# A change to a kernel

A Trainium2 kernel in raw Bass. Each change is traced through the code before it is run; then its result is given, and at the end why.

## The inputs

From the reference program:

~~~python
kernel_name = 'mk_hybrid_d1_jaxref_r4_156df9'
~~~

The reference program's inputs, by name, type and shape:

~~~text
L0_attn_a_x: float32 [2, 2048, 256]
L0_attn_a_Wq: float32 [16, 256, 16]
L0_attn_a_Wk: float32 [16, 256, 16]
L0_attn_a_Wv: float32 [16, 256, 16]
L0_attn_b_in_proj_w: float32 [8, 1024, 256]
L0_attn_b_conv_w: float32 [8, 512, 1, 4]
L0_attn_b_conv_b: float32 [8, 512]
L0_attn_b_out_proj_w: float32 [8, 256, 512]
L0_attn_b_router_w1: float32 [128, 256]
L0_attn_b_router_w2: float32 [8, 128]
L0_ffn_weight: float32 [256, 256]
~~~

## The kernel

This version passes the check below. Parts that the changes do not touch are left out, as marked.

~~~python
from contextlib import ExitStack
import numpy as np
import concourse.bass as bass
from concourse import mybir
F32 = mybir.dt.float32
F32R = mybir.dt.float32r
BF16 = mybir.dt.bfloat16
ALU = mybir.AluOpType
ACT = mybir.ActivationFunctionType
AX = mybir.AxisListType
P = 128
BATCH, SEQ, EMB = 2, 2048, 256
TOK = BATCH * SEQ
TILES = TOK // P
SBLK = TOK // 512
KC = EMB // P
HEADS, DH = 16, 16
# ... lines 18 to 23 left out
EPS = 1e-5
# ... lines 25 to 31 left out
def steps(eng, n):
    yield 0
    with eng.Fori(1, n) as i:
        yield i
def first(i):
    return isinstance(i, int) and i == 0
class Chain:
    def __init__(self, eng, sem, base=0):
        self.eng, self.sem, self.base, self.n = eng, sem, base, 0
    def __call__(self, ins):
# ... lines 42 to 203 stand in the diff
    for kb, (b, q) in enumerate(blocks):
        units = 4 * (q + 1)
        nb, nq = blocks[(kb + 1) % len(blocks)]
        maxes = [("max", nb, nq, qt, pair, ch) for qt in range(4) for pair in range(GRP // 2) for ch in range(nq + 1)]
        slots = GRP * units
        done = 0
        for u in range(units):
            for h in range(GRP):
# ... lines 212 to 224 left out
def phase_attention(nc, env, qk_parts, max_rows):
    with ExitStack() as ctx:
        def sb(name, shape, dt=F32):
            return ctx.enter_context(nc.sbuf_tensor("at_" + name, shape, dt))
        sem = env["sem"]
        ident, identb, mask_q, mask_k = env["ident"], env["identb"], env["mask_q"], env["mask_k"]
        res, v_all = env["res"], env["v_all"]
# ... lines 232 to 259 left out
        o_copied, turned, turn_chain = sem("at_o_copied"), sem("at_turned"), sem("at_turn_chain")
# ... lines 261 to 263 left out
        with nc.Block() as block:
            @block.sync
            def _(sp):
# ... lines 267 to 284 left out
            def _(pool):
                for b in range(BATCH):
                    pool.memset(vb[b][:, :, :, DH:], 1.0).then_inc(v_ones, 1)
                for g in steps(pool, NGRP):
                    for b in range(BATCH):
                        if not first(g):
                            pool.wait_ge(valued, item_end(b, g))
                        for t in range(KTILES):
                            ins = pool.tensor_copy(vb[b][:, t, :, 0:DH], v_all[:, b * KTILES + t, bass.ts(g, GRP), :])
                        ins.then_inc(v_copied[b], 1)
            @block.tensor
            def _(pe):
# ... lines 297 to 323 left out
                with pe.Fori(0, NGRP) as g:
                    s = m = v = n_lift = n_turn = 0
                    for step in order:
# ... lines 327 to 364 left out
                        else:
# ... lines 366 to 369 left out
                            ins.then_inc(turned, 1)
                            n_turn += 1
            @block.scalar
            def _(act):
                with act.Fori(0, NGRP) as g:
                    s = v = n = 0
                    for kind, b, q, u, h in [o for o in order if o[0] in ("score", "value")]:
# ... lines 377 to 385 left out
                        else:
                            v += 1
                            if u == 4 * q + 3:
                                act.wait_ge(valued, g * n_value + v)
                                if n:
                                    act.wait_ge(turned, g * n_block + n)
                                act.activation(o_t[:], ps_o[:], ACT.Copy).then_inc(o_copied, 1)
                                n += 1
            @block.vector
            def _(dve):
                def max_step(step, m, base):
                    _, b, q, qt, pair, ch = step
# ... lines 398 to 401 left out
                def lift(b, q, count, chain_base, max_base):
# ... lines 403 to 408 left out
                    dve.tensor_tensor(nm3[:, :, 2], nm_r[:], nm3[:, :, 1], ALU.subtract).then_inc(nm_ready, 1)
# ... lines 410 to 417 left out
                with dve.Fori(0, NGRP) as g:
                    m = n_lift = n_turn = 0
                    for step in order:
# ... lines 421 to 428 left out
                        elif kind == "turn":
                            dve.wait_ge(turned, g * n_block + n_turn + 1)
# ... lines 431 to 437 left out
                            link(dve.tensor_tensor(r, r, gain[:].rearrange("p t h d -> p t (h d)"), ALU.add))
                            n_turn += 1
def transposed_block(res, s):
    return res[:, bass.ts(s, 4), :].rearrange("p t d -> p (t d)").rearrange("p (c q) -> p c q", c=KC)
def phase_ffn(nc, env, name, w_t, untranspose, out=None):
    with ExitStack() as ctx:
        def sb(n, shape, dt=F32):
            return ctx.enter_context(nc.sbuf_tensor(f"{name}_{n}", shape, dt))
        def ps(n, shape):
# ... lines 447 to 472 stand in the diff
                sp.dma_start(w_raw[:], w_t.rearrange("(c p) n -> p c n", p=P)).then_inc(loaded, 16)
# ... lines 474 to 496 stand in the diff
                link(dve.tensor_scalar(nhalf[:], scale[:], -0.5, None, ALU.mult))
# ... lines 498 to 525 stand in the diff
                    for s in range(SBLK):
                        if s:
                            pe.wait_ge(joined, s)
                        for t in range(4):
                            for c in range(KC):
# ... lines 531 to 556 stand in the diff
            return ctx.enter_context(nc.sbuf_tensor("rt_" + n, shape, dt))
        def ps(n, shape):
            return ctx.enter_context(nc.psum_tensor("rt_" + n, shape, F32))
# ... lines 560 to 572 stand in the diff
        cand = sb("cand", [P, TILES, EXPERTS])
        pick1 = sb("pick1", [P, TILES, EXPERTS])
# ... lines 575 to 592 stand in the diff
                sp.dma_start(w1_raw[:], w1_t.rearrange("(c p) n -> p c n", p=P)).then_inc(loaded, 16)
                sp.dma_start(w2[:], w2_t).then_inc(loaded, 16)
                sp.wait_ge(comb_copied, 1)
                for half in range(2):
                    dst = comb_t[half * 16:(half + 1) * 16].rearrange("a e t -> (a e) t")
                    sp.dma_start(dst, comb_tt[:, half]).then_inc(stored, 16)
                sp.wait_ge(stored, 32)
            @block.gpsimd
# ... lines 601 to 638 stand in the diff
                def pick(out, top):
                    link(dve.tensor_reduce(top[:], lg[:], AX.X, ALU.max))
                    link(dve.tensor_tensor(out[:], lg[:], wide(top), ALU.not_equal))
                    link(dve.scalar_tensor_tensor(out=out[:], in0=out[:], scalar=float(EXPERTS), in1=idx[:],
                                                  op0=ALU.mult, op1=ALU.add))
                    link(dve.tensor_reduce(m2[:], out[:], AX.X, ALU.min))
                    link(dve.tensor_tensor(out[:], out[:], wide(m2), ALU.is_equal))
                link(dve.tensor_copy(lg[:], ps_l[:]))
                link(dve.tensor_reduce(m1[:], lg[:], AX.X, ALU.max))
                dve.tensor_tensor(cand[:], lg[:], wide(m1), ALU.subtract).then_inc(shifted, 1)
                dve.wait_ge(shifted, 1)
                pick(pick1, m1)
                link(dve.scalar_tensor_tensor(out=lg[:], in0=pick1[:], scalar=NEG, in1=lg[:],
                                              op0=ALU.mult, op1=ALU.add))
                pick(pick2, m1)
                link(dve.tensor_tensor(pick1[:], pick1[:], pick2[:], ALU.add))
                dve.wait_ge(exp_done, 1)
                link(dve.tensor_tensor(ex[:], ex[:], pick1[:], ALU.mult))
                link(dve.tensor_reduce(m1[:], ex[:], AX.X, ALU.add))
                link(dve.reciprocal(m2[:], m1[:]))
# ... lines 659 to 707 stand in the diff
            return ctx.enter_context(nc.sbuf_tensor("mx_" + n, shape, dt))
        def ps(n, shape):
            return ctx.enter_context(nc.psum_tensor("mx_" + n, shape, F32))
        def sem(n):
            return env["sem"]("mx_" + n)
        res, ht_hi, ht_lo = env["res"], env["ht_hi"], env["ht_lo"]
        WIN, WOUT = KC * 2 * INNER, CCH * EMB
# ... lines 715 to 717 left out
        w_raw = sb("w_raw", [P, WIN + WOUT])
        w_hi = sb("w_hi", [P, 2, WIN + WOUT], F32R)
        w_lo = sb("w_lo", [P, 2, WIN + WOUT], F32R)
# ... lines 721 to 730 left out
        part = sb("part", [P, KC, 512])
# ... lines 732 to 740 left out
        w_hi_done, w_lo_done, hist_zero = sem("w_hi"), sem("w_lo"), sem("hist_zero")
        x_made, z_made, o_made = sem("x_made"), sem("z_made"), sem("o_made")
        x_copied, gated, silu_done, hi_done = sem("x_copied"), sem("gated"), sem("silu"), sem("hi")
        tap, mul_done, lo_done = sem("tap"), sem("mul"), sem("lo")
        hist_done, weighted, added = sem("hist"), sem("weighted"), sem("added")
# ... lines 746 to 754 left out
        with nc.Block() as block:
            @block.sync
            def _(sp):
                sp.dma_start(cw[:], conv_w).then_inc(c_loaded, 16)
                sp.dma_start(cb[:], conv_b).then_inc(c_loaded, 16)
                sp.dma_start(keep[:], keep_hist).then_inc(c_loaded, 16)
                def load_weights(e):
                    sp.dma_start(w_raw[:, 0:WIN].rearrange("p (c n) -> p c n", c=KC),
                                 win_t[bass.ds(e, 1)].rearrange("a (c p) n -> p (a c) n", p=P)).then_inc(w_loaded, 16)
                    sp.dma_start(w_raw[:, WIN:].rearrange("p (c n) -> p c n", c=CCH),
                                 wout_t[bass.ds(e, 1)].rearrange("a (c p) n -> p (a c) n", p=P)).then_inc(w_loaded, 16)
                def turn(pair, last):
                    for par, e, s, j, n, prev in walk(sp, pair):
                        if isinstance(s, int) and s == 0:
                            sp.wait_ge(w_lo_done, (e + 1) * CCH)
                            load_weights(EXPERTS - 1 if last and par else e + 1)
                        sp.wait_ge(weighted, n + 1)
                        src = comb_t[bass.ds(s * 4, 4), bass.ds(e, 1), :].rearrange("a e t -> e a t")
                        sp.dma_start(comb[:, j].rearrange("p (a t) -> p a t", a=4), src.to_broadcast([P, 4, P]))\
                          .then_inc(comb_loaded[j], 16)
                load_weights(0)
                with sp.Fori(0, EXPERTS // 2 - 1) as pair:
                    turn(pair, False)
                turn(EXPERTS // 2 - 1, True)
            @block.tensor
            def _(pe):
                pe.sem_inc(o_made, ACT_BUFS)
                def gated_in(par, e, s, j, n, c):
# ... lines 783 to 786 left out
                    for out, made, freed, col in ((ps_x, x_made, x_copied, INNER), (ps_z, z_made, gated, 0)):
                        pe.wait_ge(freed, k + 1)
                        i = 0
                        for kc in range(KC):
                            hi, lo = (w_in(w, par, kc, col + c * P) for w in (w_hi, w_lo))
# ... lines 792 to 920 left out
                def low(n, c):
                    k = n * CCH + c
                    pool.wait_ge(hi_done, k + 1)
                    pool.tensor_tensor(act_lo[:, c], act_x[:, c % 2], act_hi[:, c].bitcast(F32), ALU.subtract)\
                        .then_inc(lo_done, 1)
# ... lines 926 to 949 left out
def transformer(nc, x, wq_t, wk_t, wv_t, win_t, conv_w, conv_b, wout_t, w1_t, w2_t, wf_t,
                identity, identity_b, mask_q, mask_k, max_rows, ones, keep_hist, out):
    qk_parts = nc.dram_tensor("qk_parts", [2, 3, EMB, TOK], BF16, kind="Internal").ap()
    comb_t = nc.dram_tensor("comb_t", [TILES, EXPERTS, P], F32, kind="Internal").ap()
    with ExitStack() as ctx:
        def keep(name, shape, dt=F32):
            return ctx.enter_context(nc.sbuf_tensor("sb_" + name, shape, dt))
        env = {"sem": lambda name: ctx.enter_context(nc.semaphore(name))}
        consts = {"ident": (identity, F32, P), "ones": (ones, F32, P), "identb": (identity_b, BF16, P),
                  "mask_q": (mask_q, BF16, P), "mask_k": (mask_k, BF16, P)}
        for name, (_, dt, n) in consts.items():
            env[name] = keep(name, [P, n], dt)
        env["res"] = keep("res", [P, TILES, EMB])
        env["const_loaded"], env["const_dmas"] = env["sem"]("const_loaded"), len(consts)
        with nc.Block() as block:
            @block.sync
            def _(sp):
                for name, (src, _, _) in consts.items():
                    sp.dma_start(env[name][:], src).then_inc(env["const_loaded"], 16)
                sp.wait_ge(env["const_loaded"], len(consts) * 16)
        with ExitStack() as attention:
            env["v_all"] = attention.enter_context(nc.sbuf_tensor("v_all", [P, TILES, HEADS, DH], F32))
# ... lines 972 to 975 left out
            env["ht_hi"] = mixture.enter_context(nc.sbuf_tensor("ht_hi", [P, KC, TOK], F32R))
            env["ht_lo"] = mixture.enter_context(nc.sbuf_tensor("ht_lo", [P, KC, TOK], F32R))
# ... lines 978 to 1013 left out
~~~

## The check

Each version is built for the chip and then run in the instruction-level simulator with its race detector on. The run must end, and the outputs must be finite and agree with the reference within bounds. A version can fail by a data race, a semaphore race, a deadlock, NaN or inf, wrong values, a read of memory that it has not written, or a refusal by the build. The simulator fills memory that was never written with NaN and refuses most reads of bytes that still belong to an earlier tile.

## Change 1, to the kernel above

~~~diff
--- before.py
+++ after.py
@@ -42,162 +42,223 @@
         ins.then_inc(self.sem, 1)
         self.n += 1
         self.eng.wait_ge(self.sem, self.base + self.n)
-def layernorm_stats(dve, x, work, link, var_ready, sqrt_done, k):
-    stats, mean, ve, rstd, tmp = work["stats"], work["mean"], work["ve"], work["rstd"], work["tmp"]
-    with dve.Fori(0, TILES) as i:
-        dve.bn_stats(stats[:, i, :], x[:, i, :]).then_inc(work["stats_sem"], 1)
-    dve.wait_ge(work["stats_sem"], TILES * (k + 1))
-    even, odd = stats[:, :, 1], stats[:, :, 4]
-    link(dve.tensor_tensor(mean[:], even, odd, ALU.add))
-    link(dve.tensor_scalar(mean[:], mean[:], 0.5, None, ALU.mult))
-    link(dve.tensor_tensor(tmp[:], even, odd, ALU.subtract))
-    link(dve.scalar_tensor_tensor(out=tmp[:], in0=tmp[:], scalar=0.25, in1=tmp[:], op0=ALU.mult, op1=ALU.mult))
-    link(dve.tensor_tensor(ve[:], stats[:, :, 2], stats[:, :, 5], ALU.add))
-    link(dve.scalar_tensor_tensor(out=ve[:], in0=ve[:], scalar=1.0 / EMB, in1=tmp[:], op0=ALU.mult, op1=ALU.add))
-    link(dve.tensor_scalar(ve[:], ve[:], EPS, None, ALU.add))
-    dve.tensor_copy(rstd[:], ve[:]).then_inc(var_ready, 1)
-    dve.wait_ge(sqrt_done, k + 1)
-    link(dve.reciprocal(rstd[:], work["root"][:]))
-    link(dve.tensor_tensor(tmp[:], rstd[:], rstd[:], ALU.mult))
-    link(dve.tensor_tensor(tmp[:], tmp[:], ve[:], ALU.mult))
-    link(dve.tensor_scalar(tmp[:], tmp[:], -0.5, 1.5, ALU.mult, ALU.add))
-    link(dve.tensor_tensor(rstd[:], rstd[:], tmp[:], ALU.mult))
-def layernorm_root(act, work, var_ready, sqrt_done, k):
-    act.wait_ge(var_ready, k + 1)
-    act.activation(work["root"][:], work["rstd"][:], ACT.Sqrt).then_inc(sqrt_done, 1)
-def layernorm_buffers(sb, sem, name):
-    w = {"stats": sb(name + "_stats", [P, TILES, 6])}
-    for n in ("mean", "ve", "rstd", "tmp", "root"):
-        w[n] = sb(f"{name}_{n}", [P, TILES])
-    w["stats_sem"] = sem(name + "_stats_sem")
-    return w
+def pipeline(eng, step):
+    with eng.Fori(0, SBLK // 2 - 1) as h:
+        for j in range(2):
+            step(h * 2 + j, j, True, False)
+    step(SBLK - 2, 0, False, False)
+    step(SBLK - 1, 1, False, True)
+class Norm:
+    def __init__(self, env, name, sb, ps, used=None, per=1, outputs=None):
+        sem = env["sem"]
+        self.used, self.per = used, per
+        self.env, self.res, self.outputs = env, env["res"], outputs
+        self.stats = sb("stats", [P, 2, 4, 6])
+        self.mean, self.var, self.tmp = (sb(n, [P, 2, 4]) for n in ("mean", "var", "tmp"))
+        self.rstd, self.root, self.sq, self.scaled = (sb(n, [P, 2, 4]) for n in ("rstd", "root", "sq", "scaled"))
+        self.eps, self.nhalf, self.threehalf, self.power = (sb("n_" + n, [P, 4]) for n in ("eps", "nhalf", "threehalf", "power"))
+        self.xn = sb("xn", [P, 2, 4, EMB])
+        if outputs is None:
+            self.xt_hi = sb("xt_hi", [P, 2, KC, 512], F32R)
+            self.xt_lo = sb("xt_lo", [P, 2, KC, 512], F32R)
+        self.ps_t = ps("ps_t", [P, KC, 512])
+        for n in ("var_chain", "var_ready", "root_chain", "root_done", "normed", "transposed", "high_done",
+                  "low_done", "set"):
+            setattr(self, n + "_s", sem(f"{name}_{n}"))
+    def hi(self, i, j):
+        return self.xt_hi[:, j] if self.outputs is None else self.outputs[0][:, :, bass.ds(i * 512, 512)]
+    def lo(self, i, j):
+        return self.xt_lo[:, j] if self.outputs is None else self.outputs[1][:, :, bass.ds(i * 512, 512)]
+    def constants(self, pool):
+        for buf, value in ((self.eps, EPS), (self.nhalf, -0.5), (self.threehalf, 1.5), (self.power, -0.5)):
+            pool.memset(buf[:], value).then_inc(self.set_s, 1)
+        pool.wait_ge(self.set_s, 4)
+    def root_of(self, pool, i, j):
+        link = Chain(pool, self.root_chain_s, i * 6)
+        y, sq, sc = self.root[:, j], self.sq[:, j], self.scaled[:, j]
+        pool.wait_ge(self.var_ready_s, i + 1)
+        link(pool.tensor_tensor(sc, self.var[:, j], self.eps[:], ALU.add))
+        link(pool.tensor_tensor(y, sc, self.power[:], ALU.pow))
+        link(pool.tensor_tensor(sq, y, y, ALU.mult))
+        link(pool.tensor_tensor(sq, sq, sc, ALU.mult))
+        link(pool.tensor_tensor(sq, sq, self.nhalf[:], ALU.mult))
+        link(pool.tensor_tensor(sq, sq, self.threehalf[:], ALU.add))
+        pool.tensor_tensor(self.rstd[:, j], y, sq, ALU.mult).then_inc(self.root_done_s, 1)
+    def norm(self, dve, i, j):
+        link = Chain(dve, self.var_chain_s, i * 6)
+        st = self.stats[:, j]
+        for t in range(4):
+            ins = dve.bn_stats(st[:, t], self.res[:, i * 4 + t, :])
+        link(ins)
+        even, odd = st[:, :, 1], st[:, :, 4]
+        mean, var, tmp = self.mean[:, j], self.var[:, j], self.tmp[:, j]
+        link(dve.tensor_tensor(mean, even, odd, ALU.add))
+        link(dve.tensor_scalar(mean, mean, 0.5, None, ALU.mult))
+        link(dve.tensor_tensor(tmp, even, odd, ALU.subtract))
+        link(dve.scalar_tensor_tensor(out=tmp, in0=tmp, scalar=0.25, in1=tmp, op0=ALU.mult, op1=ALU.mult))
+        link(dve.tensor_tensor(var, st[:, :, 2], st[:, :, 5], ALU.add))
+        dve.scalar_tensor_tensor(out=var, in0=var, scalar=1.0 / EMB, in1=tmp, op0=ALU.mult, op1=ALU.add)\
+           .then_inc(self.var_ready_s, 1)
+    def apply(self, dve, i, j):
+        dve.wait_ge(self.root_done_s, i + 1)
+        dve.wait_ge(self.transposed_s, i + 1)
+        for t in range(4):
+            ins = dve.tensor_scalar(self.xn[:, j, t], self.res[:, i * 4 + t, :], self.mean[:, j, t:t + 1],
+                                    self.rstd[:, j, t:t + 1], ALU.subtract, ALU.mult)
+        ins.then_inc(self.normed_s, 1)
+    def turn(self, pe, i, j):
+        pe.wait_ge(self.normed_s, i + 1)
+        pe.wait_ge(self.low_done_s, i + 1)
+        for c in range(KC):
+            for t in range(4):
+                ins = pe.transpose(self.ps_t[:, c, t * P:(t + 1) * P], self.xn[:, j, t, c * P:(c + 1) * P],
+                                   self.env["ident"][:])
+        ins.then_inc(self.transposed_s, 1)
+    def high(self, act, i, j):
+        act.wait_ge(self.transposed_s, i + 1 + 2)
+        if self.used is not None:
+            act.wait_ge(self.used, (i + 1) * self.per)
+        act.activation(self.hi(i, j), self.ps_t[:], ACT.Copy).then_inc(self.high_done_s, 1)
+    def low(self, dve, i, j):
+        dve.wait_ge(self.high_done_s, i + 1)
+        dve.tensor_tensor(self.lo(i, j), self.ps_t[:], self.hi(i, j).bitcast(F32), ALU.subtract)\
+           .then_inc(self.low_done_s, 1)
+    def wait_parts(self, pe, i):
+        pe.wait_ge(self.low_done_s, i + 1 + 1)
 def phase_project(nc, env, x, wq_t, wk_t, wv_t, qk_parts):
     with ExitStack() as ctx:
         def sb(name, shape, dt=F32):
             return ctx.enter_context(nc.sbuf_tensor("pj_" + name, shape, dt))
-        sem = env["sem"]
-        ident = env["ident"]
+        def ps(name, shape):
+            return ctx.enter_context(nc.psum_tensor("pj_" + name, shape, F32))
+        def sem(name):
+            return env["sem"]("pj_" + name)
         res, v_all = env["res"], env["v_all"]
-        ln = layernorm_buffers(sb, sem, "ln1")
         w_raw = sb("w_raw", [P, 3, KC, EMB])
         w_hi = sb("w_hi", [P, 3, KC, EMB], F32R)
         w_lo = sb("w_lo", [P, 3, KC, EMB], F32R)
-        xn = sb("xn", [P, 4, EMB])
-        xt_hi = sb("xt_hi", [P, KC, 512], F32R)
-        xt_lo = sb("xt_lo", [P, KC, 512], F32R)
-        part = sb("part", [P, 4, 3, 512], BF16)
+        part = sb("part", [P, 2, 4, 3, 512], BF16)
         rest = sb("rest", [P, 4, 512])
-        ps_t = ctx.enter_context(nc.psum_tensor("pj_ps_t", [P, KC, 512], F32))
-        ps_p = ctx.enter_context(nc.psum_tensor("pj_ps_p", [P, 6, 512], F32))
-        loaded_x, loaded_w, loaded_c = sem("pj_loaded_x"), sem("pj_loaded_w"), env["const_loaded"]
-        var_ready, sqrt_done = sem("pj_var"), sem("pj_sqrt")
-        w_hi_done, w_lo_done = sem("pj_w_hi"), sem("pj_w_lo")
-        normed, transposed = sem("pj_normed"), sem("pj_transposed")
-        hi_done, lo_done, projected = sem("pj_hi"), sem("pj_lo"), sem("pj_projected")
-        first_done, rest_done, mid_done, low_done = sem("pj_first"), sem("pj_rest"), sem("pj_mid"), sem("pj_low")
-        v_done, stored, chain = sem("pj_v_done"), sem("pj_stored"), sem("pj_chain")
+        ps_p = ps("ps_p", [P, 6, 512])
+        loaded_x, loaded_w, loaded_c = sem("loaded_x"), sem("loaded_w"), env["const_loaded"]
+        w_hi_done, w_lo_done = sem("w_hi"), sem("w_lo")
+        projected, first_done, rest_done, mid_done, low_done = (
+            sem("projected"), sem("first"), sem("rest"), sem("mid"), sem("low"))
+        norm = Norm(env, "pj_n", sb, ps, projected, 6)
+        v_done, stored = sem("v_done"), [sem("stored0"), sem("stored1")]
         with nc.Block() as block:
             @block.sync
             def _(sp):
+                for j in range(2):
+                    sp.sem_inc(stored[j], 64)
                 xv = x.rearrange("b (n p) d -> p (b n) d", p=P)
-                sp.dma_start(res[:, 0:TILES // 2, :], xv[:, 0:TILES // 2, :]).then_inc(loaded_x, 16)
-                sp.dma_start(res[:, TILES // 2:, :], xv[:, TILES // 2:, :]).then_inc(loaded_x, 16)
-                for j, w in enumerate((wq_t, wk_t, wv_t)):
-                    sp.dma_start(w_raw[:, j], w.rearrange("(c p) n -> p c n", p=P)).then_inc(loaded_w, 16)
-                for s in steps(sp, SBLK):
+                for s in range(SBLK):
+                    sp.dma_start(res[:, 4 * s:4 * s + 4, :], xv[:, 4 * s:4 * s + 4, :]).then_inc(loaded_x, 16)
+                    if s < 3:
+                        w = (wq_t, wk_t, wv_t)[s]
+                        sp.dma_start(w_raw[:, s], w.rearrange("(c p) n -> p c n", p=P)).then_inc(loaded_w, 16)
+                def step(i, p, more, last):
                     for j in range(4):
-                        sp.wait_ge(first_done, s * 4 + j + 1)
-                        sp.wait_ge(mid_done, s * 4 + j + 1)
-                        sp.wait_ge(low_done, s * 4 + j + 1)
-                        dst = qk_parts[j // 2, :, (j % 2) * P:(j % 2 + 1) * P, bass.ts(s, 512)]
-                        sp.dma_start(dst.rearrange("a p t -> p a t"), part[:, j]).then_inc(stored, 16)
-                sp.wait_ge(stored, SBLK * 4 * 16)
+                        dst = qk_parts[j // 2, :, (j % 2) * P:(j % 2 + 1) * P, bass.ds(i * 512, 512)]
+                        sp.wait_ge(mid_done, i * 4 + j + 1)
+                        sp.wait_ge(low_done, i * 4 + j + 1 + 4)
+                        sp.dma_start(dst.rearrange("a p t -> p a t"), part[:, p, j]).then_inc(stored[p], 16)
+                pipeline(sp, step)
+                for j in range(2):
+                    sp.wait_ge(stored[j], (SBLK // 2 + 1) * 64)
             @block.scalar
             def _(act):
+                act.sem_inc(v_done, 2)
                 act.wait_ge(loaded_w, 48)
                 act.activation(w_hi[:], w_raw[:], ACT.Copy).then_inc(w_hi_done, 1)
-                layernorm_root(act, ln, var_ready, sqrt_done, 0)
-                for s in steps(act, SBLK):
-                    act.wait_ge(transposed, s + 1)
-                    if not first(s):
-                        act.wait_ge(projected, s * 6)
-                    act.activation(xt_hi[:], ps_t[:], ACT.Copy).then_inc(hi_done, 1)
+                norm.high(act, 0, 0)
+                def step(i, p, more, last):
+                    if not last:
+                        norm.high(act, i + 1, 1 - p)
+                    act.wait_ge(stored[p], (i - p) * 32 + 64)
                     for j in range(4):
-                        act.wait_ge(projected, s * 6 + j + 1)
-                        if not first(s):
-                            act.wait_ge(stored, (s * 4) * 16)
-                        act.activation(part[:, j, 0], ps_p[:, j], ACT.Copy).then_inc(first_done, 1)
+                        act.wait_ge(projected, i * 6 + j + 1 + 12)
+                        act.activation(part[:, p, j, 0], ps_p[:, j], ACT.Copy).then_inc(first_done, 1)
+                    for j in range(2):
+                        act.wait_ge(projected, i * 6 + j + 5 + 12)
+                        act.activation(v_all[:, bass.ds(i * 4 + 2 * j, 2), :, :].rearrange("p a h d -> p (a h d)"),
+                                       ps_p[:, 4 + j], ACT.Copy).then_inc(v_done, 1)
                     for j in range(4):
-                        act.wait_ge(rest_done, s * 4 + j + 1)
-                        act.activation(part[:, j, 1], rest[:, j], ACT.Copy).then_inc(mid_done, 1)
-                    for j in range(2):
-                        act.wait_ge(projected, s * 6 + 5 + j)
-                        act.activation(v_all[:, bass.ds(s * 4 + 2 * j, 2), :, :].rearrange("p a h d -> p (a h d)"),
-                                       ps_p[:, 4 + j], ACT.Copy).then_inc(v_done, 1)
+                        act.wait_ge(rest_done, i * 4 + j + 1 + 4)
+                        act.activation(part[:, p, j, 1], rest[:, j], ACT.Copy).then_inc(mid_done, 1)
+                pipeline(act, step)
             @block.gpsimd
             def _(pool):
-                for s in steps(pool, SBLK):
+                pool.sem_inc(low_done, 4)
+                norm.constants(pool)
+                norm.root_of(pool, 0, 0)
+                norm.root_of(pool, 1, 1)
+                def step(i, p, more, last):
+                    if more:
+                        norm.root_of(pool, i + 2, p)
                     for j in range(4):
-                        pool.wait_ge(mid_done, s * 4 + j + 1)
-                        pool.tensor_tensor(part[:, j, 2], rest[:, j], part[:, j, 1], ALU.subtract).then_inc(low_done, 1)
+                        pool.wait_ge(mid_done, i * 4 + j + 1)
+                        pool.tensor_tensor(part[:, p, j, 2], rest[:, j], part[:, p, j, 1], ALU.subtract)\
+                            .then_inc(low_done, 1)
+                pipeline(pool, step)
             @block.vector
             def _(dve):
-                link = Chain(dve, chain)
-                dve.wait_ge(loaded_x, 32)
+                dve.sem_inc(rest_done, 4)
+                for i in range(2):
+                    dve.wait_ge(loaded_x, 16 * (i + 1))
+                    norm.norm(dve, i, i)
+                    norm.apply(dve, i, i)
                 dve.wait_ge(w_hi_done, 1)
                 dve.tensor_tensor(w_lo[:], w_raw[:], w_hi[:].bitcast(F32), ALU.subtract).then_inc(w_lo_done, 1)
-                layernorm_stats(dve, res, ln, link, var_ready, sqrt_done, 0)
-                for s in steps(dve, SBLK):
-                    if not first(s):
-                        dve.wait_ge(transposed, s)
-                    for t in range(4):
-                        i = s * 4 + t
-                        ins = dve.tensor_scalar(xn[:, t], res[:, i, :], ln["mean"][:, bass.ds(i, 1)],
-                                                ln["rstd"][:, bass.ds(i, 1)], ALU.subtract, ALU.mult)
-                    ins.then_inc(normed, 1)
-                    dve.wait_ge(hi_done, s + 1)
-                    dve.tensor_tensor(xt_lo[:], ps_t[:], xt_hi[:].bitcast(F32), ALU.subtract).then_inc(lo_done, 1)
+                norm.low(dve, 0, 0)
+                dve.wait_ge(loaded_x, 16 * SBLK)
+                def step(i, p, more, last):
+                    if not last:
+                        norm.low(dve, i + 1, 1 - p)
+                    if more:
+                        norm.norm(dve, i + 2, p)
                     for j in range(4):
-                        dve.wait_ge(first_done, s * 4 + j + 1)
-                        if not first(s):
-                            dve.wait_ge(low_done, s * 4 - 3 + j)
-                        dve.tensor_tensor(rest[:, j], ps_p[:, j], part[:, j, 0], ALU.subtract).then_inc(rest_done, 1)
+                        dve.wait_ge(first_done, i * 4 + j + 1)
+                        dve.wait_ge(low_done, i * 4 + j + 1)
+                        dve.tensor_tensor(rest[:, j], ps_p[:, j], part[:, p, j, 0], ALU.subtract).then_inc(rest_done, 1)
+                        if j == 0 and more:
+                            norm.apply(dve, i + 2, p)
+                pipeline(dve, step)
             @block.tensor
             def _(pe):
+                pe.sem_inc(norm.transposed_s, 2)
+                pe.sem_inc(norm.low_done_s, 1)
+                pe.sem_inc(projected, 12)
                 pe.wait_ge(loaded_c, env["const_dmas"] * 16)
+                norm.turn(pe, 0, 0)
                 pe.wait_ge(w_lo_done, 1)
-                for s in steps(pe, SBLK):
-                    pe.wait_ge(normed, s + 1)
-                    if not first(s):
-                        pe.wait_ge(lo_done, s)
-                    for c in range(KC):
-                        for t in range(4):
-                            ins = pe.transpose(ps_t[:, c, t * P:(t + 1) * P], xn[:, t, c * P:(c + 1) * P], ident[:])
-                    ins.then_inc(transposed, 1)
-                    pe.wait_ge(lo_done, s + 1)
+                def step(i, p, more, last):
+                    if not last:
+                        norm.turn(pe, i + 1, 1 - p)
+                    norm.wait_parts(pe, i)
+                    hi, lo = norm.xt_hi[:, p], norm.xt_lo[:, p]
                     for j in range(4):
-                        if not first(s):
-                            pe.wait_ge(rest_done, s * 4 - 3 + j)
+                        pe.wait_ge(rest_done, i * 4 + j + 1)
                         n = 0
                         for c in range(KC):
                             cols = slice((j % 2) * P, (j % 2 + 1) * P)
-                            for a, b in ((w_hi, xt_hi), (w_hi, xt_lo), (w_lo, xt_hi)):
+                            for a, b in ((w_hi, hi), (w_hi, lo), (w_lo, hi)):
                                 ins = pe.matmul(ps_p[:, j], a[:, j // 2, c, cols], b[:, c],
                                                 start=(n == 0), stop=(n == 3 * KC - 1))
                                 n += 1
                         ins.then_inc(projected, 1)
                     for j in range(2):
-                        if not first(s):
-                            pe.wait_ge(v_done, s * 2 - 1 + j)
+                        pe.wait_ge(v_done, i * 2 + j + 1)
                         for t in range(2):
                             n = 0
                             tok = slice((2 * j + t) * P, (2 * j + t + 1) * P)
                             for c in range(KC):
-                                for a, b in ((xt_hi, w_hi), (xt_lo, w_hi), (xt_hi, w_lo)):
+                                for a, b in ((hi, w_hi), (lo, w_hi), (hi, w_lo)):
                                     ins = pe.matmul(ps_p[:, 4 + j, t * EMB:(t + 1) * EMB], a[:, c, tok], b[:, 2, c],
                                                     start=(n == 0), stop=(n == 3 * KC - 1))
                                     n += 1
                         ins.then_inc(projected, 1)
+                pipeline(pe, step)
 def attention_order():
     blocks = [(b, q) for b in range(BATCH) for q in range(QBLK)]
     order = []
@@ -447,26 +508,19 @@
             return ctx.enter_context(nc.psum_tensor(f"{name}_{n}", shape, F32))
         def sem(n):
             return env["sem"](f"{name}_{n}")
-        ident, ones = env["ident"], env["ones"]
-        res = env["res"]
-        ln = layernorm_buffers(sb, env["sem"], name + "_ln")
+        ident, ones, res = env["ident"], env["ones"], env["res"]
         w_raw = sb("w_raw", [P, KC, EMB])
         w_tern = sb("w_tern", [P, KC, EMB], F32R)
         below = sb("below", [P, KC, EMB])
         absum = sb("absum", [P, 1])
         scale, half, nhalf = sb("scale", [P, 1]), sb("half", [P, 1]), sb("nhalf", [P, 1])
-        xn = sb("xn", [P, 4, EMB])
-        xt_hi = sb("xt_hi", [P, KC, 512], F32R)
-        xt_lo = sb("xt_lo", [P, KC, 512], F32R)
-        ps_t = ps("ps_t", [P, KC, 512])
         ps_f = ps("ps_f", [P, 4, EMB])
         ps_w = ps("ps_w", [P, 512])
         ps_a = ps("ps_a", [P, 4, EMB])
-        loaded, summed, total = sem("loaded"), sem("summed"), sem("total")
-        tern, var_ready, sqrt_done = sem("tern"), sem("var"), sem("sqrt")
-        normed, transposed, hi_done, lo_done = sem("normed"), sem("transposed"), sem("hi"), sem("lo")
+        loaded, summed, total, tern = sem("loaded"), sem("summed"), sem("total"), sem("tern")
         made, added, chain = sem("made"), sem("added"), sem("chain")
         turned, joined, stored = sem("turned"), sem("joined"), sem("stored")
+        norm = Norm(env, name + "_n", sb, ps, made)
         with nc.Block() as block:
             @block.sync
             def _(sp):
@@ -474,23 +528,41 @@
                 if out is not None:
                     ov = out.rearrange("b (n p) d -> p (b n) d", p=P)
                     with sp.Fori(0, SBLK) as s:
-                        sp.wait_ge(added, s + 1)
+                        sp.wait_ge(added, s + 1 + 1)
                         sp.dma_start(ov[:, bass.ts(s, 4), :], res[:, bass.ts(s, 4), :]).then_inc(stored, 16)
                     sp.wait_ge(stored, SBLK * 16)
             @block.scalar
             def _(act):
-                layernorm_root(act, ln, var_ready, sqrt_done, 0)
-                for s in steps(act, SBLK):
-                    act.wait_ge(transposed, s + 1)
-                    if not first(s):
-                        act.wait_ge(made, s)
-                    act.activation(xt_hi[:], ps_t[:], ACT.Copy).then_inc(hi_done, 1)
+                if untranspose:
+                    for s in range(SBLK):
+                        act.wait_ge(turned, s + 1)
+                        act.activation(res[:, 4 * s:4 * s + 4, :], ps_a[:], ACT.Copy).then_inc(joined, 1)
+                norm.high(act, 0, 0)
+                def step(i, p, more, last):
+                    if not last:
+                        norm.high(act, i + 1, 1 - p)
+                pipeline(act, step)
+            @block.gpsimd
+            def _(pool):
+                norm.constants(pool)
+                norm.root_of(pool, 0, 0)
+                norm.root_of(pool, 1, 1)
+                def step(i, p, more, last):
+                    if more:
+                        norm.root_of(pool, i + 2, p)
+                pipeline(pool, step)
             @block.vector
             def _(dve):
+                dve.sem_inc(added, 1)
                 link = Chain(dve, chain)
                 dve.wait_ge(loaded, 16)
                 link(dve.tensor_reduce(absum[:], w_raw[:], AX.XY, ALU.add, apply_absolute_value=True))
                 dve.tensor_copy(half[:], absum[:]).then_inc(summed, 1)
+                for i in range(2):
+                    if untranspose:
+                        dve.wait_ge(joined, i + 1)
+                    norm.norm(dve, i, i)
+                    norm.apply(dve, i, i)
                 dve.wait_ge(total, 1)
                 link(dve.tensor_scalar(scale[:], ps_w[:, 0:1], 1.0 / (EMB * EMB), EPS, ALU.mult, ALU.max))
                 link(dve.tensor_scalar(half[:], scale[:], 0.5, None, ALU.mult))
@@ -498,28 +570,26 @@
                 link(dve.tensor_scalar(below[:], w_raw[:], nhalf[:, 0:1], None, ALU.is_lt))
                 dve.scalar_tensor_tensor(out=w_tern[:], in0=w_raw[:], scalar=half[:, 0:1], in1=below[:],
                                          op0=ALU.is_gt, op1=ALU.subtract).then_inc(tern, 1)
+                norm.low(dve, 0, 0)
                 if untranspose:
-                    with dve.Fori(0, SBLK) as s:
-                        dve.wait_ge(turned, s + 1)
-                        dve.tensor_copy(res[:, bass.ts(s, 4), :], ps_a[:]).then_inc(joined, 1)
                     dve.wait_ge(joined, SBLK)
-                layernorm_stats(dve, res, ln, link, var_ready, sqrt_done, 0)
-                for s in steps(dve, SBLK):
-                    if not first(s):
-                        dve.wait_ge(transposed, s)
-                    for t in range(4):
-                        i = s * 4 + t
-                        ins = dve.tensor_scalar(xn[:, t], res[:, i, :], ln["mean"][:, bass.ds(i, 1)],
-                                                ln["rstd"][:, bass.ds(i, 1)], ALU.subtract, ALU.mult)
-                    ins.then_inc(normed, 1)
-                    dve.wait_ge(hi_done, s + 1)
-                    dve.tensor_tensor(xt_lo[:], ps_t[:], xt_hi[:].bitcast(F32), ALU.subtract).then_inc(lo_done, 1)
-                    dve.wait_ge(made, s + 1)
-                    r = res[:, bass.ds(s * 4, 4), :]
+                def step(i, p, more, last):
+                    if not last:
+                        norm.low(dve, i + 1, 1 - p)
+                    if more:
+                        norm.norm(dve, i + 2, p)
+                    dve.wait_ge(made, i + 1 + 2)
+                    r = res[:, bass.ds(i * 4, 4), :]
                     dve.scalar_tensor_tensor(out=r, in0=ps_f[:], scalar=scale[:, 0:1], in1=r,
                                              op0=ALU.mult, op1=ALU.add).then_inc(added, 1)
+                    if more:
+                        norm.apply(dve, i + 2, p)
+                pipeline(dve, step)
             @block.tensor
             def _(pe):
+                pe.sem_inc(norm.transposed_s, 2)
+                pe.sem_inc(norm.low_done_s, 1)
+                pe.sem_inc(made, 2)
                 pe.wait_ge(summed, 1)
                 pe.matmul(ps_w[:, 0:1], ones[:], half[:], start=True, stop=True).then_inc(total, 1)
                 if untranspose:
@@ -531,26 +601,22 @@
                                 ins = pe.transpose(ps_a[:, t, c * P:(c + 1) * P],
                                                    transposed_block(res, s)[:, c, t * P:(t + 1) * P], ident[:])
                         ins.then_inc(turned, 1)
+                norm.turn(pe, 0, 0)
                 pe.wait_ge(tern, 1)
-                for s in steps(pe, SBLK):
-                    pe.wait_ge(normed, s + 1)
-                    if not first(s):
-                        pe.wait_ge(lo_done, s)
-                    for c in range(KC):
-                        for t in range(4):
-                            ins = pe.transpose(ps_t[:, c, t * P:(t + 1) * P], xn[:, t, c * P:(c + 1) * P], ident[:])
-                    ins.then_inc(transposed, 1)
-                    pe.wait_ge(lo_done, s + 1)
-                    if not first(s):
-                        pe.wait_ge(added, s)
+                def step(i, p, more, last):
+                    if not last:
+                        norm.turn(pe, i + 1, 1 - p)
+                    norm.wait_parts(pe, i)
+                    pe.wait_ge(added, i + 1)
                     for t in range(4):
                         n = 0
                         for c in range(KC):
-                            for a in (xt_hi, xt_lo):
-                                ins = pe.matmul(ps_f[:, t], a[:, c, t * P:(t + 1) * P], w_tern[:, c],
+                            for a in (norm.xt_hi, norm.xt_lo):
+                                ins = pe.matmul(ps_f[:, t], a[:, p, c, t * P:(t + 1) * P], w_tern[:, c],
                                                 start=(n == 0), stop=(n == 2 * KC - 1))
                                 n += 1
                     ins.then_inc(made, 1)
+                pipeline(pe, step)
 def phase_router(nc, env, w1_t, w2_t, comb_t):
     with ExitStack() as ctx:
         def sb(n, shape, dt=F32):
@@ -560,13 +626,13 @@
         def sem(n):
             return env["sem"]("rt_" + n)
         ident, res, ht_hi, ht_lo = env["ident"], env["res"], env["ht_hi"], env["ht_lo"]
-        ln = layernorm_buffers(sb, env["sem"], "rt_ln")
+        norm = Norm(env, "rt_n", sb, ps, outputs=(ht_hi, ht_lo))
         w1_raw = sb("w1_raw", [P, KC, RH])
         w1_hi = sb("w1_hi", [P, KC, RH], F32R)
         w1_lo = sb("w1_lo", [P, KC, RH], F32R)
         w2 = sb("w2", [P, EXPERTS])
-        xn = sb("xn", [P, 4, EMB])
-        rh = sb("rh", [P, 512])
+        res_cur = sb("res_cur", [P, 2, 4, EMB])
+        rh = sb("rh", [P, 2, 512])
         lg = sb("lg", [P, TILES, EXPERTS])
         ex = sb("ex", [P, TILES, EXPERTS])
         idx = sb("idx", [P, TILES, EXPERTS])
@@ -575,18 +641,16 @@
         pick2 = sb("pick2", [P, TILES, EXPERTS])
         m1, m2 = sb("m1", [P, TILES]), sb("m2", [P, TILES])
         comb_tt = sb("comb_tt", [P, 2, P])
-        ps_t = ps("ps_t", [P, KC, 512])
         ps_r = ps("ps_r", [P, 512])
         ps_l = ps("ps_l", [P, TILES, EXPERTS])
         ps_b = ps("ps_b", [P, KC, 512])
         ps_c = ps("ps_c", [P, 2, P])
         loaded, w1_hi_done, w1_lo_done = sem("loaded"), sem("w1_hi"), sem("w1_lo")
-        var_ready, sqrt_done = sem("var"), sem("sqrt")
-        normed, transposed, hi_done, lo_done = sem("normed"), sem("transposed"), sem("hi"), sem("lo")
         hidden, silu_done, logit = sem("hidden"), sem("silu"), sem("logit")
         shifted, exp_done, comb_done, comb_turned, comb_copied = (
             sem("shifted"), sem("exp"), sem("comb"), sem("comb_turned"), sem("comb_copied"))
-        turned, kept, chain, stored, idx_done = sem("turned"), sem("kept"), sem("chain"), sem("stored"), sem("idx")
+        moved, turned, kept = sem("moved"), sem("turned"), sem("kept")
+        chain, stored, idx_done = sem("chain"), sem("stored"), sem("idx")
         with nc.Block() as block:
             @block.sync
             def _(sp):
@@ -601,38 +665,50 @@
             def _(pool):
                 pool.iota(idx[:], pattern=[[0, TILES], [1, EXPERTS]], base=0, channel_multiplier=0,
                           allow_small_or_imprecise_dtypes=True).then_inc(idx_done, 1)
+                norm.constants(pool)
+                norm.root_of(pool, 0, 0)
+                norm.root_of(pool, 1, 1)
+                def step(i, p, more, last):
+                    if more:
+                        norm.root_of(pool, i + 2, p)
+                    pool.wait_ge(turned, i + 1)
+                    pool.tensor_copy(res_cur[:, p], res[:, bass.ds(i * 4, 4), :]).then_inc(moved, 1)
+                pipeline(pool, step)
             @block.scalar
             def _(act):
+                act.sem_inc(silu_done, 1)
+                act.sem_inc(kept, 1)
                 act.wait_ge(loaded, 32)
                 act.activation(w1_hi[:], w1_raw[:], ACT.Copy).then_inc(w1_hi_done, 1)
-                layernorm_root(act, ln, var_ready, sqrt_done, 0)
-                for s in steps(act, SBLK):
-                    act.wait_ge(transposed, s + 1)
-                    act.activation(ht_hi[:, :, bass.ts(s, 512)], ps_t[:], ACT.Copy).then_inc(hi_done, 1)
-                    act.wait_ge(hidden, s + 1)
-                    if not first(s):
-                        act.wait_ge(logit, s)
-                    act.activation(rh[:], ps_r[:], ACT.Silu).then_inc(silu_done, 1)
+                norm.high(act, 0, 0)
+                def step(i, p, more, last):
+                    if not last:
+                        norm.high(act, i + 1, 1 - p)
+                    act.wait_ge(hidden, i + 1)
+                    act.wait_ge(logit, i + 1)
+                    act.activation(rh[:, p], ps_r[:], ACT.Silu).then_inc(silu_done, 1)
+                    act.wait_ge(turned, i + 1 + 2)
+                    act.activation(transposed_block(res, i), ps_b[:], ACT.Copy).then_inc(kept, 1)
+                pipeline(act, step)
                 act.wait_ge(shifted, 1)
                 act.activation(ex[:], cand[:], ACT.Exp).then_inc(exp_done, 1)
             @block.vector
             def _(dve):
                 link = Chain(dve, chain)
+                for i in range(2):
+                    norm.norm(dve, i, i)
+                    norm.apply(dve, i, i)
                 dve.wait_ge(w1_hi_done, 1)
                 dve.tensor_tensor(w1_lo[:], w1_raw[:], w1_hi[:].bitcast(F32), ALU.subtract).then_inc(w1_lo_done, 1)
-                layernorm_stats(dve, res, ln, link, var_ready, sqrt_done, 0)
-                for s in steps(dve, SBLK):
-                    if not first(s):
-                        dve.wait_ge(transposed, s)
-                    for t in range(4):
-                        i = s * 4 + t
-                        ins = dve.tensor_scalar(xn[:, t], res[:, i, :], ln["mean"][:, bass.ds(i, 1)],
-                                                ln["rstd"][:, bass.ds(i, 1)], ALU.subtract, ALU.mult)
-                    ins.then_inc(normed, 1)
-                    dve.wait_ge(hi_done, s + 1)
-                    dve.tensor_tensor(ht_lo[:, :, bass.ts(s, 512)], ps_t[:], ht_hi[:, :, bass.ts(s, 512)].bitcast(F32),
-                                      ALU.subtract).then_inc(lo_done, 1)
-                dve.wait_ge(logit, SBLK)
+                norm.low(dve, 0, 0)
+                def step(i, p, more, last):
+                    if not last:
+                        norm.low(dve, i + 1, 1 - p)
+                    if more:
+                        norm.norm(dve, i + 2, p)
+                        norm.apply(dve, i + 2, p)
+                pipeline(dve, step)
+                dve.wait_ge(logit, SBLK + 2)
                 dve.wait_ge(idx_done, 1)
                 def wide(a):
                     return a[:].unsqueeze(2).to_broadcast([P, TILES, EXPERTS])
@@ -659,49 +735,44 @@
                 dve.tensor_tensor(ex[:], ex[:], wide(m2), ALU.mult).then_inc(comb_done, 1)
                 dve.wait_ge(comb_turned, 1)
                 dve.tensor_copy(comb_tt[:], ps_c[:]).then_inc(comb_copied, 1)
-                for s in range(SBLK):
-                    dve.wait_ge(turned, s + 1)
-                    dve.tensor_copy(transposed_block(res, s), ps_b[:]).then_inc(kept, 1)
             @block.tensor
             def _(pe):
+                pe.sem_inc(norm.transposed_s, 2)
+                pe.sem_inc(norm.low_done_s, 1)
+                pe.sem_inc(logit, 2)
+                pe.sem_inc(turned, 2)
+                norm.turn(pe, 0, 0)
                 pe.wait_ge(w1_lo_done, 1)
-                for s in steps(pe, SBLK):
-                    pe.wait_ge(normed, s + 1)
-                    if not first(s):
-                        pe.wait_ge(lo_done, s)
-                    for c in range(KC):
-                        for t in range(4):
-                            ins = pe.transpose(ps_t[:, c, t * P:(t + 1) * P], xn[:, t, c * P:(c + 1) * P], ident[:])
-                    ins.then_inc(transposed, 1)
-                    pe.wait_ge(lo_done, s + 1)
-                    if not first(s):
-                        pe.wait_ge(silu_done, s)
+                def step(i, p, more, last):
+                    if not last:
+                        norm.turn(pe, i + 1, 1 - p)
+                    norm.wait_parts(pe, i)
+                    pe.wait_ge(silu_done, i + 1)
                     n = 0
                     for c in range(KC):
                         for a, b in ((w1_hi, ht_hi), (w1_hi, ht_lo), (w1_lo, ht_hi)):
-                            ins = pe.matmul(ps_r[:], a[:, c], b[:, c, bass.ts(s, 512)],
+                            ins = pe.matmul(ps_r[:], a[:, c], b[:, c, bass.ds(i * 512, 512)],
                                             start=(n == 0), stop=(n == 3 * KC - 1))
                             n += 1
                     ins.then_inc(hidden, 1)
-                    pe.wait_ge(silu_done, s + 1)
+                    pe.wait_ge(kept, i + 1)
+                    pe.wait_ge(moved, i + 1)
                     for t in range(4):
-                        ins = pe.matmul(ps_l[:, bass.ds(s * 4 + t, 1), :].rearrange("p a e -> p (a e)"),
-                                        rh[:, t * P:(t + 1) * P], w2[:], start=True, stop=True)
-                    ins.then_inc(logit, 1)
-                for s in range(SBLK):
-                    if s:
-                        pe.wait_ge(kept, s)
-                    for c in range(KC):
-                        for t in range(4):
-                            ins = pe.transpose(ps_b[:, c, t * P:(t + 1) * P], res[:, 4 * s + t, c * P:(c + 1) * P],
+                        for c in range(KC):
+                            ins = pe.transpose(ps_b[:, c, t * P:(t + 1) * P], res_cur[:, p, t, c * P:(c + 1) * P],
                                                ident[:])
                     ins.then_inc(turned, 1)
-                    if s == 0:
-                        pe.wait_ge(comb_done, 1)
-                        for half in range(2):
-                            ins = pe.transpose(ps_c[:, half], ex[:, half * 16:(half + 1) * 16, :]
-                                               .rearrange("p a e -> p (a e)"), ident[:])
-                        ins.then_inc(comb_turned, 1)
+                    pe.wait_ge(silu_done, i + 1 + 1)
+                    for t in range(4):
+                        ins = pe.matmul(ps_l[:, bass.ds(i * 4 + t, 1), :].rearrange("p a e -> p (a e)"),
+                                        rh[:, p, t * P:(t + 1) * P], w2[:], start=True, stop=True)
+                    ins.then_inc(logit, 1)
+                pipeline(pe, step)
+                pe.wait_ge(comb_done, 1)
+                for half in range(2):
+                    ins = pe.transpose(ps_c[:, half], ex[:, half * 16:(half + 1) * 16, :]
+                                       .rearrange("p a e -> p (a e)"), ident[:])
+                ins.then_inc(comb_turned, 1)
 def phase_mixture(nc, env, win_t, conv_w, conv_b, wout_t, comb_t, keep_hist):
     with ExitStack() as ctx:
         def sb(n, shape, dt=F32):
~~~

### Trace

**1. Inventory.**
- Shared helpers: `layernorm_*` is removed. `pipeline` and class `Norm` arrive, with double-buffered `stats`, `mean`, `var`, `rstd`, `xn`, `xt_hi/lo`, a 2-bank `ps_t` and nine semaphores. The root moves to GpSimd with `ALU.pow`.
- Project: x is loaded by 8 DMAs. `part` is doubled, `stored` becomes a pair, credits come from `sem_inc`, and `loaded_x` is waited on at 16, 32 and 128.
- FFN: same pipeline; ScalarE now evacuates `ps_a`; `made` gets credit 2 and `added` credit 1.
- Router: `res_cur`, two `rh` slots and `moved` are new. The turning of `res` moves into the pipeline, and `kept` moves to ScalarE.

**2. Pipeline indices.** `Fori(0, 3)` gives i = 0..5 with j = i % 2. The tail steps are 6 (p = 0) and 7 (p = 1). `more` holds for i ≤ 5, so `norm(i + 2)` reaches 7. `not last` covers i + 1 ≤ 7. All 8 blocks are covered once.

**3. Do the chain bases match?** In `norm` the links are: last bn_stats 1, mean 2 and 3, tmp 4 and 5, first var 6. In `root_of` they are sc, y and four sq, which is also 6. Both match `i * 6`. Block 2 starts at 12 and its first link waits for 13. Settled.

**4. Norm buffers.** `var[:, 0]` is rewritten by norm(2). By then DVE has passed `root_done_s >= 1` in apply(0), so GpSimd has finished reading it. `rstd[:, 0]` is rewritten after var_ready 3, which comes from a DVE instruction behind apply(0) in a strict FIFO. `xn[:, 0]` for block 2 waits transposed >= 3; with credit 2 that means turn(0). `high(i)` waits i + 3, the real turn of i. `turn(1)` waits low_done >= 2, which is credit 1 plus low(0). `constants` writes `eps`, `nhalf`, `threehalf` and `power` and waits for 4 before use. All operands are in SBUF on GpSimd. Whether the builder takes `pow` there the Trainium skill does not say, and no printed line refuses it.

**5. Credits in project.** `high(i)` waits projected >= 6(i + 1) with credit 12: block 2 needs 18, so block 0's six groups are done and `xt_hi[:, 0]` is free. The PE wait rest_done >= 4i + j + 1 with credit 4 gives 5 + j at i = 1, which is rest j of block 0. v_done >= 2i + j + 1 with credit 2 is likewise the preceding block. DVE rewrites `rest[:, j]` on low_done >= 4i + j + 1 with credit 4, after GpSimd read the old one. Each of these credits is issued by the engine that owns the later increments. The exception is `norm.low_done_s`, credited by PE but raised by DVE. Only PE waits on it, and DVE's first raise follows high(0), which follows turn(0), which follows the credit. That is ordered.

**6. `stored`.** The ScalarE wait (i - p) * 32 + 64 gives 64, 64, 128, 128 and at i = 6, 256. Could partial completions of different batches fill it? At i = 2 only block 0's four DMAs exist on `stored[0]`: block 2's wait for mids that ScalarE has not yet issued. Credit 64 plus 64 is the full count. The final value is 64 + 256 = 320 = (4 + 1) * 64. Closed by the parity split.

**7. `loaded_x`.** SP issues, with no wait between them, `for s in range(SBLK): sp.dma_start(res[:, 4 * s:4 * s + 4, :], ...).then_inc(loaded_x, 16)`. Up to eight loads are in flight on one semaphore, whose full count is 128. DVE runs `dve.wait_ge(loaded_x, 16 * (i + 1))` for i = 0, 1 and then reads blocks 0 and 1 of `res` in `bn_stats`. Does 16 mean that load 0 landed? Each load is split over up to 16 SDMA engines that finish independently. Engines 0 to 7 can finish load 0 and then load 1, giving 16 while engines 8 to 15 still owe part of load 0. The Trainium skill's DMA page says exactly this of two DMAs in flight sharing one semaphore, and asks for one semaphore per in-flight slot. The issue order on SP does not order completions.

**8. Does another line close it?** The wait `16 * SBLK` stands after both norm/apply pairs. `w_hi_done` rests on `loaded_w`, and also comes after them. `const_loaded` covers other transfers. The removed code waited for 32 with exactly two loads, a full total. So the waits for 16 and 32 can be met by different sets of increments, and the read of `res` behind them is unprotected too.

**9. Progress in project.** At step 0 PE turn(1) needs normed 2 and low(0), both before DVE's pipeline. ScalarE high(1) follows, then DVE low(1). GpSimd root_of(2) precedes its mid waits, and DVE apply(2) follows rest 0. No cycle appears.

**10. FFN.** High uses made >= i + 1 with credit 2, so blocks up to i - 2 are consumed. PE waits added >= i + 1 with credit 1, so `ps_f` of i - 1 has been read. The output DMA waits added >= s + 2, block s itself. For the untranspose, PE waits joined s, and DVE waits joined i + 1, then SBLK before its loop. Clean.

**11. Router.** GpSimd refills `res_cur[:, p]` on turned >= i + 1 with credit 2: turns up to i - 2. PE turns after moved i + 1. ScalarE overwrites block i of `res` after turned i + 3, which follows the move and, through normed, apply(i). `ps_b` is protected by kept >= i + 1 with credit 1, `rh` by logit >= i + 1 with credit 2. The end wait SBLK + 2 is the full logit count.

**12. Space.** Project uses 2 + 6 = 8 PSUM banks, as before. Its SBUF grows by about 24 KiB to roughly 140 KiB per partition, well below the limit.

**13. Weighing.** The one fault found is on `loaded_x`: partial waits on a semaphore shared by in-flight loads. It is met at the first DVE wait of the kernel, before any downstream work. The semaphore race is the primary form, and a data race on `res` is its consequence. The remaining doubts are whether the detector treats same-queue loads as ordered, and `pow` on GpSimd. The forecast is a semaphore race.

Verdict before the run: it fails with a semaphore race (chance of passing: 17 in 100).

### Result

The version failed with a semaphore race.

~~~text
SemaphoreRace: DVE (I-584) waits for semaphore $101 pj_loaded_x >= 16, which can be met by SP (I-75) (incremented it to 16) and also by SP (I-83) (incremented it to 96): on hardware the wait may pass after either.
~~~

## Trying a fix

Step 7 found this fault: DVE (I-584) is its first wait, pj_loaded_x >= 16; SP (I-75) and SP (I-83), reaching 16 and 96, are unordered loads. Blocks 0 and 1 each need their own semaphore; the other six can share one awaited at its total.

~~~diff
--- before.py
+++ after.py
@@ -141,5 +141,6 @@
         rest = sb("rest", [P, 4, 512])
         ps_p = ps("ps_p", [P, 6, 512])
-        loaded_x, loaded_w, loaded_c = sem("loaded_x"), sem("loaded_w"), env["const_loaded"]
+        loaded_x = [sem(f"loaded_x{n}") for n in range(3)]
+        loaded_w, loaded_c = sem("loaded_w"), env["const_loaded"]
         w_hi_done, w_lo_done = sem("w_hi"), sem("w_lo")
         projected, first_done, rest_done, mid_done, low_done = (
@@ -154,5 +155,5 @@
                 xv = x.rearrange("b (n p) d -> p (b n) d", p=P)
                 for s in range(SBLK):
-                    sp.dma_start(res[:, 4 * s:4 * s + 4, :], xv[:, 4 * s:4 * s + 4, :]).then_inc(loaded_x, 16)
+                    sp.dma_start(res[:, 4 * s:4 * s + 4, :], xv[:, 4 * s:4 * s + 4, :]).then_inc(loaded_x[min(s, 2)], 16)
                     if s < 3:
                         w = (wq_t, wk_t, wv_t)[s]
@@ -206,5 +207,5 @@
                 dve.sem_inc(rest_done, 4)
                 for i in range(2):
-                    dve.wait_ge(loaded_x, 16 * (i + 1))
+                    dve.wait_ge(loaded_x[i], 16)
                     norm.norm(dve, i, i)
                     norm.apply(dve, i, i)
@@ -212,5 +213,5 @@
                 dve.tensor_tensor(w_lo[:], w_raw[:], w_hi[:].bitcast(F32), ALU.subtract).then_inc(w_lo_done, 1)
                 norm.low(dve, 0, 0)
-                dve.wait_ge(loaded_x, 16 * SBLK)
+                dve.wait_ge(loaded_x[2], 16 * (SBLK - 2))
                 def step(i, p, more, last):
                     if not last:
~~~

Blocks 0 and 1 now have one load per semaphore, awaited at its full 16. Blocks 2 to 7 share the third, awaited at 96, the total of six loads, before the pipeline reads them. No partial wait on loaded_x remains. Two extra semaphores are a small risk. A later race or a numeric fault may have been hidden, but the credits and parity waits recount cleanly, so a pass is expected. Chance of passing: 80 in 100.

The patched version passed the check.

The patched version passed the check; it was not run on a chip. The patch cures the fault: each of the three waits now asks for the full total on its semaphore, and blocks 0 and 1 can still start before the other loads land. It gives up no overlap and costs two more semaphores. The run confirms that the build accepts them, and the check found no further fault behind the race.

## Why change 1 failed

The rule comes from the message and from the Trainium skill's DMA page: of loads in flight together on one semaphore, no count of that semaphore below the full count over all of them proves that one has landed, because they can fill each other's count. Before the change, a wait for 32 over exactly two loads, a full total, protected the reads of `res`.

The fault could show on a chip: by that page, `bn_stats` may read parts of `res` that have not landed. This was not run on a chip.

The trace in hindsight. The forecast was right. Step 7 decided it, and step 8 rightly ruled out the other waits as protection. The recounts of steps 3, 6, 7 and 12 hold: six links per chain, 320 as the last `stored` value, 128 as the full load count, 8 PSUM banks. The result settles both doubts left in step 13: the detector does not take these loads from the same queue as ordered, and the build accepted `pow` on GpSimd, since the version reached the simulator. The patched version passed with `pow` still in place.

To carry over. When a change splits one load into several DMAs so that compute can start early, check what each wait counts. A DMA on the same semaphore that the wait does not count is safe if its increment is ordered after the wait, or after the increments that the wait counts. If it is ordered after neither, wait for the total that includes it, or give the DMAs that the wait counts a semaphore of their own.
